# A change to a kernel

A Trainium2 kernel in raw Bass. Each change is traced through the code before it is run; then its result is given, and at the end why.

## The inputs

From the reference program:

~~~python
kernel_name = 'mk_seq_postln_d1_jaxref_r8_7d66d2'
~~~

The reference program's inputs, by name, type and shape:

~~~text
L0_attn_x: float32 [4, 1024, 256]
L0_attn_in_proj_w: float32 [1160, 256]
L0_attn_conv_w: float32 [640, 4]
L0_attn_conv_b: float32 [640]
L0_attn_dt_bias: float32 [8]
L0_attn_A_log: float32 [8]
L0_attn_D: float32 [8]
L0_attn_ssm_norm_w: float32 [512]
L0_attn_out_proj_w: float32 [256, 512]
L0_attn_norm_mamba_w: float32 [256]
L0_attn_norm_moe_w: float32 [256]
L0_attn_gate_w: float32 [8, 256]
L0_attn_w1: float32 [8, 1024, 256]
L0_attn_w2: float32 [8, 256, 1024]
L0_attn_sp1_w: float32 [128, 256]
L0_attn_sp1_b: float32 [128]
L0_attn_sp2_w: float32 [128, 128]
L0_attn_sp2_b: float32 [128]
L0_attn_harm_w: float32 [5, 128]
L0_attn_harm_b: float32 [5]
L0_attn_unc_w: float32 [1, 128]
L0_attn_unc_b: float32 [1]
L0_attn_tox_w: float32 [1, 128]
L0_attn_tox_b: float32 [1]
L0_ffn_w_gate: int8 [256, 1024]
L0_ffn_w_up: int8 [256, 1024]
L0_ffn_w_down: int8 [1024, 256]
L0_ffn_s_gate: float32 [1024]
L0_ffn_s_up: float32 [1024]
L0_ffn_s_down: float32 [256]
~~~

## The kernel

This version passes the check below. Parts that the changes do not touch are left out, as marked.

~~~python
from contextlib import ExitStack
import concourse.bass as bass
from concourse import mybir
F32 = mybir.dt.float32
F32R = mybir.dt.float32r
I32 = mybir.dt.int32
U32 = mybir.dt.uint32
I8 = mybir.dt.int8
ALU = mybir.AluOpType
ACT = mybir.ActivationFunctionType
AX = mybir.AxisListType
P = 128
D = 256
# ... lines 14 to 27 left out
CH = GT // P
NG = T // GT
# ... lines 30 to 59 left out
def wait(eng, sem, value):
    if value > 0:
        eng.wait_ge(sem, value)
# ... lines 63 to 65 left out
NQ = CH * NG
SEQ = L // P
LA_T, DECAYS, CONVS, X_INS, XMS = 2, 4, 3, 3, 3
# ... lines 69 to 80 left out
    def __call__(self, instruction, passed=None):
# ... lines 82 to 96 left out
def whole_layer(nc, io, dram, cst, routing, lasting, out):
    ctx, mamba_mem, expert_mem, ffn_mem = ExitStack(), ExitStack(), ExitStack(), ExitStack()
    with ctx:
# ... lines 100 to 105 left out
        with mamba_mem:
# ... lines 107 to 109 left out
            x_in = sb("x_in", [P, X_INS, CH, D])
# ... lines 111 to 129 left out
            x_len = sb("x_len", [P, CH])
# ... lines 131 to 133 left out
            stat = sb("stat", [P, 3, CH])
# ... lines 135 to 152 left out
            h1 = sb("h1", [P, 2, D])
            x_res = sb("x_res", [P, 2, CH, D])
# ... lines 155 to 200 left out
        with ffn_mem:
# ... lines 202 to 217 left out
            f_norm = sb("norm", [P, 3, CH])
# ... lines 219 to 240 left out
        s = {n: sem(n) for n in (
            "filled", "constants_ready", "weights_in", "a_in", "conv_in", "small_in", "w_split", "a_exp", "a_ready", "iota_ready",
            "x_loaded0", "x_loaded1", "x_loaded2", "ss_ready", "ms_ready", "rs_ready", "xn_ready", "ht_done",
# ... lines 244 to 248 left out
            "yg_ready", "yss_ready", "sum_done", "out_done", "ms2_ready", "rs2_ready", "h1_ready",
            "xres_ready", "hss_ready", "ms3_ready", "rs3_ready", "xm_ready",
            "gate_in", "gate_link", "wg_done", "wg_ready", "xlen_ready", "xgate_ready", "logit_ready", "route_link", "hot_ready", "rank_done", "rank_read", "rows_ready", "back_ready",
            "xres_stored", "xm_sent0", "xm_sent1", "counts_link", "back_filled")}
        es = {n: sem("e_" + n) for n in (
            "w_in", "w0_split", "w_split", "w_ready", "pad_filled", "x_in", "xt_done", "x_hi_ready",
            "x_lo_ready", "h_done", "h_act_ready", "h_hi_ready", "h_lo_ready", "y_done", "y_out",
            "y_stored", "pool_passed", "pe_passed", "w8_in", "share_exp", "share_link", "ffn_w_ready")}
        fs = {n: sem("f_" + n) for n in (
            "scales_in", "back_in0", "back_in1", "res_in0", "res_in1", "mixed_one", "mixed_both",
            "mix_stats", "mix_moments", "var_ready", "rs_ready", "shift_ready", "x1_ready",
# ... lines 260 to 294 left out
        def _(sp):
            def load(g):
                wait(sp, s["xres_ready"], CH * (g - X_INS + 1))
                sp.dma_start(x_in[:, g % X_INS], io["x"][g]).then_inc(s[f"x_loaded{g % X_INS}"], 16)
# ... lines 299 to 305 left out
            def fetch(q):
                g, c = divmod(q, CH)
# ... lines 308 to 313 left out
            def store(g):
                wait(sp, s["xres_stored"], 16 * g)
                sp.wait_ge(s["xres_ready"], CH * (g + 1))
                sp.dma_start(dram["x_res"][g], x_res[:, g % 2]).then_inc(s["xres_stored"], 16)
# ... lines 318 to 338 left out
            def rows_in(row, i):
                sp.wait_ge(es["xt_done"], i + 1)
                sp.dma_start(x_rows[:], dram["sent"][bass.ds(row, ROWS), :].rearrange("(r p) d -> p r d", p=P))\
                    .then_inc(es["x_in"], 16)
            for it in range(-4, NQ):
# ... lines 344 to 350 left out
                if w == 1 and 0 <= g - 2:
                    if g - 2 + X_INS < NG:
                        load(g - 2 + X_INS)
# ... lines 354 to 375 left out
            sp.wait_ge(s["xres_stored"], 16 * NG)
            def f_fetch(g):
                if g >= 2:
                    sp.wait_ge(fs["mixed_one"], g - 1)
                sp.dma_start(f_res[:, g % 2], dram["x_res"][g]).then_inc(fs[f"res_in{g % 2}"], 16)
# ... lines 381 to 387 left out
            def half_in(row, i):
                sp.wait_ge(es["xt_done"], i + 1)
                sp.dma_start(x_rows[:, 0, :], dram["sent"][bass.ds(row, P), :]).then_inc(es["x_in"], 16)
# ... lines 391 to 406 left out
            sp.wait_ge(s["back_filled"], 16 * (MAX_ITEMS - FILLED))
            for g in range(2, NG):
                f_fetch(g)
            for g in range(NG - 1):
                f_store(g)
            for j, (c, end) in enumerate(PIECES):
                sp.wait_ge(fs["end_out"], j + 1)
                sp.dma_start(out[NG - 1][:, c:end], f_out[:, 1, c:end]).then_inc(fs["out_stored1"], 16)
            sp.wait_ge(fs["out_stored0"], 16 * (NG // 2))
            sp.wait_ge(fs["out_stored1"], 16 * (NG // 2 - 1 + len(PIECES)))
        @block.gpsimd
        def _(pool):
            for n in ("ident", "le", "gt", "lt", "ones"):
                i = nc.gpsimd.memset(cst[n][:], 0.0 if n == "ident" else 1.0)
            i.then_inc(s["filled"], 1)
            pool.wait_ge(s["filled"], 1)
            for n, op, mult, step in (("ident", ALU.not_equal, 1, -1), ("le", ALU.is_ge, -1, 1),
                                      ("gt", ALU.is_gt, 1, -1), ("lt", ALU.is_gt, -1, 1)):
                m = cst[n][:]
                nc.gpsimd.affine_select(out=m, in_=m, compare_op=op, fill=1.0 if n == "ident" else 0.0,
                                        base=0, pattern=[[step, P]], channel_multiplier=mult)
            nc.gpsimd.memset(zero1[:], 0.0)
            nc.gpsimd.memset(zeros[:].bitcast(F32), 0.0)
            nc.gpsimd.memset(half[:], -0.5).then_inc(s["constants_ready"], 1)
            pool.wait_ge(s["constants_ready"], 1)
            nc.gpsimd.iota(iota_e[:], pattern=[[1, NE]], base=0, channel_multiplier=0,
                           allow_small_or_imprecise_dtypes=True).then_inc(s["iota_ready"], 1)
            nc.gpsimd.iota(base_e[:], pattern=[[REGION, NE]], base=0, channel_multiplier=0,
                           allow_small_or_imprecise_dtypes=True).then_inc(s["iota_ready"], 1)
            def norm(g):
                pool.wait_ge(s["ms_ready"], g + 1)
                nc.gpsimd.tensor_tensor(stat[:, 2, :], stat[:, 1, :], half[:], ALU.pow)\
                    .then_inc(s["rs_ready"], 1)
            def spread(g, c, part):
                n = CH * g + c
                if part == 0:
                    pool.wait_ge(s["la_hi_ready"], g + 1)
                    wait(pool, s["seg_done"], 2 * (n - LA_T + 1))
                else:
# ... lines 446 to 451 stand in the diff
                wait(pool, s["xend_ready"], keeps(CH * (g - 1)))
                nc.gpsimd.tensor_tensor(dt_end[:, g % 2], dt[:, g % 2], pex[:, g % 2, 32:64], ALU.mult).then_inc(s["dtend_ready"], 1)
            def decayed_state(q):
                pool.wait_ge(s["state_ready"], keeps(q))
                pool.wait_ge(s["pex_ready"], q // CH + 1)
                at = 2 * CH * NH + q % CH * NH // 2
                nc.gpsimd.tensor_tensor(state_p[:], state[:], bcast(pex[:, q // CH % 2, at:at + NH // 2], 2, HD),
                                        ALU.mult).then_inc(s["statep_ready"], 1)
            def y_norm(q):
                pool.wait_ge(s["ms2_ready"], q + 1)
                nc.gpsimd.tensor_tensor(tail_stat[:, q % 2, 2:3], tail_stat[:, q % 2, 1:2], half[:, 0:1], ALU.pow)\
                    .then_inc(s["rs2_ready"], 1)
            def h1_norm(q):
                pool.wait_ge(s["ms3_ready"], q + 1)
                nc.gpsimd.tensor_tensor(rs3_all[:, q:q + 1], tail_stat[:, q % 2, 4:5], half[:, 0:1], ALU.pow)\
                    .then_inc(s["rs3_ready"], 1)
            def send(g, chunks):
                if chunks[0] == 0:
                    pool.wait_ge(s["rows_ready"], g + 1)
                    wait(pool, s[f"xm_sent{g % 2}"], 16 * 2 * CH * (g // 2))
                for c in chunks:
                    pool.wait_ge(s["xm_ready"], CH * g + c + 1)
                    for k in range(2):
                        n = 2 * c + k
                        nc.gpsimd.indirect_dma_start(
                            out=dram["sent"], out_offset=bass.IndirectOffsetOnAxis(ap=row_u[:, g % 2, n:n + 1], axis=0),
                            in_=xm[:, g % XMS, c, :], in_offset=None).then_inc(s[f"xm_sent{g % 2}"], 16)
            pool_passed = Pass(pool, es["pool_passed"])
            def load_weights(e, source):
                pool.wait_ge(es["w_ready"], 2 * e)
                pool.dma_start(stage[:], io["w12"][source]).then_inc(es["w_in"], 16)
            def split(e, par):
                pool.wait_ge(es["w_in"], 16 * (e + 1))
                pool_passed()
                for n in range(2):
                    t = slice(n * half_w, (n + 1) * half_w)
                    nc.gpsimd.tensor_copy(ew_hi[par][:, t], stage[:, t]).then_inc(es["w_split"], 1)
                    pool.wait_ge(es["w_split"], 2 * e + n - 1)
                    nc.gpsimd.tensor_tensor(ew_lo[par][:, t], stage[:, t], ew_hi[par][:, t].bitcast(F32),
                                            ALU.subtract).then_inc(es["w_ready"], 1)
            for it in range(-7, NQ):
                g, w = window(it)
                ahead = 0 <= g < NG
                if it == NQ - CH:
                    pool.wait_ge(s["xbc_ready"], KC * NG)
                    pool.wait_ge(s["z_done"], NQ)
                    pool.dma_start(stage[:], io["w12"][0]).then_inc(es["w_in"], 16)
                if 0 <= it < NQ and 0 < it % SEQ < SEQ - 1:
                    decayed_state(it)
                if 0 <= it < NQ:
# ... lines 502 to 511 stand in the diff
                    send(g - 3, (1,))
                if w == 0 and 0 <= g - 4:
# ... lines 514 to 526 stand in the diff
            send(NG - 2, (1, 2, 3))
            load_weights(1, 1)
            send(NG - 1, (0, 1, 2, 3))
            pool.wait_ge(s["counts_link"], 1 + COUNT_LINKS)
            split(1, 1)
            load_weights(2, 2)
            pool_passed.times = NE // 2 - 1
            with pool.Fori(1, NE // 2) as pair:
                for par in range(2):
                    e = 2 * pair + par
                    freed = pool.value_load(table[0:1, bass.ds(FIRST - 1 + e, 1)], min_val=0,
                                            max_val=MAX_ITEMS + EARLY)
                    pool.wait_ge(es["y_done"], freed + 1)
                    split(e, par)
                    if par == 0:
                        load_weights(e + 1, e + 1)
                    else:
                        load_weights(e + 1, pool.snap((e + 1) % NE))
            pool.wait_ge(es["w_in"], 16 * (NE + 1))
            pool_passed.done()
            sent_by(pool, NG)
            def f_gather(g, share_of=range(2 * CH)):
                if g >= 2:
                    pool.wait_ge(fs["mixed_both"], g - 1)
                for n in share_of:
                    at = 2 * CH * g + n
                    nc.gpsimd.indirect_dma_start(
                        out=f_back[:, g % 2, n // 2, n % 2, :], out_offset=None, in_=dram["back"],
                        in_offset=bass.IndirectOffsetOnAxis(ap=f_rows[:, at:at + 1], axis=0))\
                        .then_inc(fs[f"back_in{g % 2}"], 16)
            def f_deviation(g, tile, ready, read, done):
                pool.wait_ge(fs[ready], g + 1)
                if g:
                    pool.wait_ge(fs[read], g)
                nc.gpsimd.tensor_tensor(tile[:, 1], tile[:, 0], half[:], ALU.pow).then_inc(fs[done], 1)
            ended = pool.value_load(table[0:1, FIRST + NE:FIRST + NE + 1], min_val=EARLY,
                                    max_val=MAX_ITEMS + EARLY)
            need = [pool.value_load(table[0:1, NEED + k:NEED + k + 1], min_val=1, max_val=MAX_ITEMS + EARLY)
                    for k in range(2)]
            pool.wait_ge(s["back_ready"], 1)
# ... lines 567 to 572 left out
            f_deviation(0, f_norm, "var_ready", "x1_ready", "rs_ready")
            f_deviation(1, f_norm, "var_ready", "x1_ready", "rs_ready")
# ... lines 575 to 577 left out
            for g in range(NG + 1):
                if 1 <= g and g + 1 < NG:
                    f_deviation(g + 1, f_norm, "var_ready", "x1_ready", "rs_ready")
# ... lines 581 to 590 left out
        def _(act):
            def squares(g):
                out = xm[:, 1] if g == 1 else x_norm
                act.wait_ge(s[f"x_loaded{g % X_INS}"], 16 * (g // X_INS + 1))
                wait(act, s["ms_ready"], g)
                if g != 1:
                    wait(act, s["ht_done"], KD * g)
                for c in range(CH):
                    nc.scalar.activation(out[:, c], x_in[:, g % X_INS, c, :], ACT.Square,
                                         accum_out=stat[:, 0, c:c + 1]).then_inc(s["ss_ready"], 1)
# ... lines 601 to 606 left out
            def norm(g):
                act.wait_ge(s["rs_ready"], g + 1)
                act.wait_ge(s["ht_done"], KD * g)
                for c in range(CH):
                    nc.scalar.activation(x_norm[:, c, :], x_in[:, g % X_INS, c, :], ACT.Copy, scale=stat[:, 2, c:c + 1])\
                        .then_inc(s["xn_ready"], 1)
# ... lines 613 to 664 left out
            def skip_in(q):
                g, c = divmod(q, CH)
# ... lines 667 to 674 left out
            def h1_squares(q):
                act.wait_ge(s["h1_ready"], q + 1)
                wait(act, s["hss_ready"], q)
                wait(act, s["ms3_ready"], q - 1)
                nc.scalar.activation(h1_sq[:], h1[:, q % 2], ACT.Square, accum_out=tail_stat[:, q % 2, 3:4])\
                    .then_inc(s["hss_ready"], 1)
            def normalize(q):
                g, c = divmod(q, CH)
# ... lines 683 to 685 left out
                nc.scalar.activation(xm[:, g % XMS, c, :], h1[:, q % 2], ACT.Copy, scale=rs3_all[:, q:q + 1])\
# ... lines 687 to 700 left out
                                         scale=moe_w[:, k:k + 1]).then_inc(es["x_hi_ready"], 1)
            def silu(i, p):
                act.wait_ge(es["h_done"], pairs * i + p + 1)
                if p == 0:
                    act.wait_ge(es["y_done"], i + 1)
                nc.scalar.activation(flat(eh_hi[:, 2 * p:2 * p + 2]), h_ps[p][:], ACT.Silu)\
                    .then_inc(es["h_hi_ready"], 1)
                nc.scalar.activation(h_ps[p][:], h_ps[p][:], ACT.Silu)\
                    .then_inc(es["h_act_ready"], 1)
            def silu_half(i, p):
                act.wait_ge(es["h_done"], pairs * i + p + 1)
                if p == 0:
                    act.wait_ge(es["y_done"], i + 1)
                h = h_ps[p][:].rearrange("p (n t) -> p n t", n=2)[:, :, 0:P]
                nc.scalar.activation(eh_hi[:, 2 * p:2 * p + 2, 0:P], h, ACT.Silu).then_inc(es["h_hi_ready"], 1)
                nc.scalar.activation(h, h, ACT.Silu).then_inc(es["h_act_ready"], 1)
            def y_store_half(i, at):
                act.wait_ge(es["y_stored"], 16 * (i + 1))
                act.wait_ge(es["y_done"], i + 2)
                nc.scalar.activation(y_rows[:, 0, :], ey_ps[0][:, 0:D], ACT.Copy).then_inc(es["y_out"], RT)
                act.wait_ge(es["y_out"], RT * (i + 1) + 1)
                act.dma_start(dram["back"][bass.ds(at * P, P), :], y_rows[:, 0, :]).then_inc(es["y_stored"], 16)
            def y_store(i, at):
                act.wait_ge(es["y_stored"], 16 * (i + 1))
                act.wait_ge(es["y_done"], i + 2)
                for r in range(RT):
                    nc.scalar.activation(y_rows[:, r, :], ey_ps[r][:, 0:D], ACT.Copy).then_inc(es["y_out"], 1)
                act.wait_ge(es["y_out"], RT * (i + 1) + 1)
                act.dma_start(dram["back"][bass.ds(at * P, ROWS), :]
                              .rearrange("(r p) d -> p r d", p=P), y_rows[:]).then_inc(es["y_stored"], 16)
            for it in range(-7, NQ):
                g, w = window(it)
                ahead, scan = 0 <= g < NG, 0 <= it < NQ
                if w == 0 and ahead:
                    h_parts(g)
                    if g == 0:
                        squares(1)
                        act.wait_ge(s["small_in"], 16 * SMALL_DMAS)
                if ahead and w == 1:
# ... lines 740 to 747 stand in the diff
                if ahead and w == 3:
                    conv_out(g, 3)
                    conv_out(g, 4)
# ... lines 751 to 756 stand in the diff
                    if ahead:
                        raw_out(g, 0)
                        tap(g, 0)
                    if 0 <= g - 1 < NG:
                        seg_exp(g - 1, 2)
                if ahead and w == 1:
                    raw_out(g, 2)
                    raw_out(g, 3)
                    tap(g, 2)
                if ahead and w == 2:
                    z_out(g, 0)
                    z_out(g, 1)
                if ahead and w == 3:
                    sums_exp(g)
                    seg_exp(g, 0)
                    seg_exp(g, 1)
                if 0 <= it - 2:
                    normalize(it - 2)
                if 0 <= it + 1 < NQ and (it + 1) % SEQ != SEQ - 1:
                    b_out(it + 1)
                if w == 3 and 1 <= g + 1 < NG:
                    norm(g + 1)
                if 0 <= it - 1 < NQ:
                    h1_squares(it - 1)
                if w == 0:
                    if 0 <= g - 1 < NG:
                        seg_exp(g - 1, 3, (0,))
                    if ahead:
                        raw_out(g, 1)
                        softplus(g)
                    if 0 <= g - 1 < NG:
                        seg_exp(g - 1, 3, (1,))
                    if 0 <= g - 3 < NG - 1:
                        rank_out(g - 3)
                    if ahead:
                        tap(g, 1)
                if ahead and w == 1:
                    raw_out(g, 4)
                    tap(g, 3)
                if ahead and w == 2:
# ... lines 797 to 880 left out
            for n in range(NG * KF):
                g, f = divmod(n, KF)
# ... lines 883 to 907 left out
        def _(pe):
# ... lines 909 to 1029 left out
            def front(q):
                g, c = divmod(q, CH)
                t = slice(c * P, (c + 1) * P)
                if c == 0:
                    pe.wait_ge(s["xbc_ready"], KC * (g + 1))
                    pe.wait_ge(s[f"c_moved{g % 2}"], 16 * C_DMAS * (g // 2 + 1))
                wait(pe, s["xdt_ready"], q)
                wait(pe, s["xend_ready"], keeps(q))
                for k in range(KI):
                    nc.tensor.transpose(x_ps[:, k * P:(k + 1) * P], xbc[:, g % 2, k, t], ident[:])
                wait(pe, s["b_ready"], keeps(q))
                wait(pe, s["m_ready"], q)
                wait(pe, s["ms2_ready"], q - 1)
                nc.tensor.transpose(bt_ps, xbc[:, g % 2, KC - 1, t], ident[:])
                mm(cb_ps, xbc[:, g % 2, KC - 1, t], c_low[:, g % 2, t], start=True, stop=True)\
                    .then_inc(s["s1_done"], 1)
            def out_proj(q):
                pe.wait_ge(s["yg_ready"], q + 1)
                wait(pe, s["h1_ready"], q)
# ... lines 1049 to 1076 left out
            def x_transposes(i):
                pe.wait_ge(es["x_in"], 16 * (i + 1))
# ... lines 1079 to 1111 left out
            for it in range(-7, NQ):
                g, w = window(it)
                ahead, scan = 0 <= g < NG, 0 <= it < NQ
# ... lines 1115 to 1120 left out
                if ahead and w == 0:
# ... lines 1122 to 1126 left out
                if 0 <= it + 1 < NQ:
                    front(it + 1)
                if 0 <= it + 1 < NQ and w != 3:
                    open_sums(it + 1)
                if w == 0:
                    if ahead:
# ... lines 1133 to 1137 left out
                    if ahead:
                        dt_proj(g, 2)
                        dt_proj(g, 3)
                if ahead and w == 1:
                    tile(g, 2)
                    tile(g, 3)
                if ahead and w == 2:
                    z_tile(g, 0)
                    z_tile(g, 1)
                if ahead and w == 3:
# ... lines 1148 to 1152 left out
                if w == 0:
                    if 0 <= g - 1 < NG:
                        seg(g - 1, 3, (0,))
                    if ahead:
# ... lines 1157 to 1161 left out
                if ahead and w == 1:
                    tile(g, 4)
                if ahead and w == 2:
# ... lines 1165 to 1242 left out
                                  max_val=MAX_ITEMS + EARLY)
            for k in range(LAST):
                i = ended + k
                pe.wait_ge(es["x_lo_ready"], KD * (i + 1))
                for p in range(pairs):
                    pe.wait_ge(es["h_lo_ready"], pairs * i + 1)
                    up(1, p)
                if k < LAST - 1:
                    x_transposes(i + 1)
                else:
                    f_transposes(0)
                down(i, 1)
            for g in range(NG):
                for f in range(KF):
                    f_unit(g, f)
                    if g and f:
                        f_down(g - 1, f - 1)
                    if g and f == KF - 1:
                        f_down(g - 1, f)
                    if f == (4 if g else 5) and g + 1 < NG:
                        f_transposes(g + 1)
            for f in range(KF):
                f_down(NG - 1, f)
        @block.vector
        def _(dve):
            tt, stt, ts = nc.vector.tensor_tensor, nc.vector.scalar_tensor_tensor, nc.vector.tensor_scalar
            dve.sem_inc(es["h_lo_ready"], 1)
            nc.vector.memset(table[:, 0:FIRST], 0)
            nc.vector.memset(table[:, FIRST:FIRST + 1], EARLY)
            nc.vector.memset(table[:, FIRST + 1:], 0)
            nc.vector.memset(raw[:, 0, :, 0:TAPS - 1], 0.0).then_inc(s["halo_ready"], 1)
            nc.vector.memset(sums_e[:], 0.0)
            nc.vector.memset(la_pad[:], 0.0)
            nc.vector.memset(c_low[NS:2 * NS], 0.0)
            def moment(g):
                dve.wait_ge(s["ss_ready"], CH * (g + 1))
                ts(stat[:, 1, :], stat[:, 0, :], 1.0 / D, RMS_EPS, ALU.mult, ALU.add)\
                    .then_inc(s["ms_ready"], 1)
            def norm(g):
                dve.wait_ge(s["rs_ready"], g + 1)
# ... lines 1283 to 1291 stand in the diff
                    dve.wait_ge(s["h_hi_ready"], KD * g + k + 1)
                    tt(h_lo[:, k], proj_ps[1 - k][:], h_hi[:, k].bitcast(F32), ALU.subtract)\
                        .then_inc(s["h_lo_ready"], 1)
            def scales():
                dve.wait_ge(s["iota_ready"], 2)
                dve.wait_ge(s["small_in"], 16 * SMALL_DMAS)
                nc.vector.tensor_copy(run[:, 0, :], base_e[:]).then_inc(s["counts_link"], 1)
                nc.vector.tensor_copy(gt_r[:], gt[:])
                for k in range(KI):
                    ts(w_out[:, k, 0:D], w_out[:, k, 0:D], ssm_w[:, k:k + 1], None, ALU.mult)
            def gate_columns():
                dve.wait_ge(s["wg_done"], 1)
                for k in range(KI):
                    i = ts(w_out[:, k, D:OUT_W], wg_ps[:, k], ssm_w[:, k:k + 1], None, ALU.mult)
                i.then_inc(s["wg_ready"], 1)
            def softplus_in(g):
                link = Link(dve, s["soft_link"], SOFT_LINKS * g)
                v = pre[:, :, 0:NH]
                dve.wait_ge(s["dt_done"], g + 1)
                link(tt(pre[:], dt_ps[:, :, 0], dt_bias[:], ALU.add))
                link(tt(pre[:], dt_ps[:, :, 1], pre[:], ALU.add))
                stt(soft[:, 1].rearrange("p (c h) -> p c h", c=CH), v, -1.0, v, ALU.mult, ALU.min).then_inc(s["soft_in"], 1)
                dve.wait_ge(s["xlen_ready"], g + 1)
                tt(x_gate[:, g % 3], pre[:, :, NH:DTG], bcast(x_len[:], 2, NE), ALU.mult).then_inc(s["xgate_ready"], 1)
            def softplus_out(g):
                link = Link(dve, s["soft_link"], SOFT_LINKS * g + 2)
                v, u, ln = pre[:, :, 0:NH], soft[:, 2], soft[:, 3]
                p, m, d = soft[:, 4], soft[:, 5], soft[:, 6]
                dve.wait_ge(s["soft_exp"], 2 * (g + 1))
                link(ts(p, u, -0.25, 1.0 / 3, ALU.mult, ALU.add))
                link(tt(d, p, u, ALU.mult))
                link(stt(p, d, -0.5, u, ALU.add, ALU.mult))
                link(stt(d, p, 1.0, u, ALU.add, ALU.mult))
                link(tt(p, d, ln, ALU.subtract))
                link(ts(m, u, SMALL, None, ALU.is_lt))
                link(tt(d, p, m, ALU.mult))
                link(tt(p, d, ln, ALU.add))
                link(stt(dt[:, g % 2].rearrange("p (c h) -> p c h", c=CH), v, 0.0, p.rearrange("p (c h) -> p c h", c=CH),
                         ALU.max, ALU.add))
                link(tt(m, dt[:, g % 2], a_neg[:].rearrange("p c h -> p (c h)"), ALU.mult))
# ... lines 1332 to 1353 left out
            def grown_c(q):
                g, c = divmod(q, CH)
# ... lines 1356 to 1359 left out
            def middle(q):
                g, c = divmod(q, CH)
# ... lines 1362 to 1364 left out
                dve.wait_ge(s["intra_done"], 2 * (q + 1))
                z = z_act[:, g % 2, :, c * P:(c + 1) * P].rearrange("p (b k) t -> p b k t", b=2)
                tt(y_gated[:, q % 2].rearrange("p (b k) t -> p b k t", b=2), y_ps, z, ALU.mult).then_inc(s["yg_ready"], 1)
            def hand_on(q):
                dve.wait_ge(s["state_done"], 2 * keeps(q + 1))
                wait(dve, s["inter_done"], 4 * inters(q + 1))
                if q % SEQ:
                    dve.wait_ge(s["statep_ready"], mids(q + 1))
                    tt(flat(state[:]), flat(state_p[:]), state_ps, ALU.add).then_inc(s["state_ready"], 1)
                else:
                    nc.vector.tensor_copy(flat(state[:]), state_ps).then_inc(s["state_ready"], 1)
            def front(q):
                g, c = divmod(q, CH)
                dve.wait_ge(s["s1_done"], q + 1)
                tt(cb_ps, cb_ps, le[:], ALU.mult).then_inc(s["cb_ready"], 1)
                wait(dve, s["intra_done"], 2 * (q - 1))
                tt(x_dt[:, q % 2], x_ps[:].rearrange("p (h d) -> p h d", h=NH),
                   bcast(dt[:, g % 2, c * NH:(c + 1) * NH], 2, HD), ALU.mult).then_inc(s["xdt_ready"], 1)
                if q % SEQ != SEQ - 1:
                    dve.wait_ge(s["dtend_ready"], g + 1)
                    wait(dve, s["state_done"], 2 * keeps(q - 1))
                    tt(x_end[:, q % 2], x_ps[:].rearrange("p (h d) -> p h d", h=NH),
                       bcast(dt_end[:, g % 2, c * NH:(c + 1) * NH], 2, HD), ALU.mult).then_inc(s["xend_ready"], 1)
                dve.wait_ge(s["decay_ready"], 2 * q + 2)
                dve.wait_ge(s["cb_ready"], q + 1)
                m = decay[:, q % DECAYS]
                tt(m, m, bcast(cb_ps, 1, NH), ALU.mult).then_inc(s["m_ready"], 1)
            def y_moment(q):
                dve.wait_ge(s["sum_done"], q + 1)
                wait(dve, s["rs2_ready"], q - 1)
                ts(tail_stat[:, q % 2, 1:2], sum_ps, 1.0 / DI, RMS_EPS, ALU.mult, ALU.add)\
                    .then_inc(s["ms2_ready"], 1)
            def residual(q):
                g, c = divmod(q, CH)
                dve.wait_ge(s["out_done"], q + 1)
                dve.wait_ge(s["rs2_ready"], q + 1)
                wait(dve, s["xm_ready"], q - 1)
                wait(dve, s["xres_ready"], q - 1)
                x = x_in[:, g % X_INS, c, :]
                dve.wait_ge(s["xgate_ready"], g + 1)
# ... lines 1405 to 1416 stand in the diff
                ts(tail_stat[:, q % 2, 4:5], tail_stat[:, q % 2, 3:4], 1.0 / D, RMS_EPS, ALU.mult, ALU.add)\
                    .then_inc(s["ms3_ready"], 1)
            def route_a(g):
                link = Link(dve, s["route_link"], ROUTE_LINKS * g)
                dve.wait_ge(s["logit_ready"], CH * (g + 1))
                for c in range(CH):
                    r = nc.vector.max(top[:, c, :], logits[:, g % 2, c, :])
                link(r)
                for c in range(CH):
                    r = nc.vector.max_index(top_i[:, c, :], top[:, c, :], logits[:, g % 2, c, :])
                link(r)
                link(nc.vector.tensor_copy(top_f[:], top_i[:]))
                wait(dve, s["rank_done"], g)
                for k in range(2):
                    r = tt(hot[:, k], bcast(iota_e[:], 1, CH), top_f[:, :, k:k + 1].to_broadcast([P, CH, NE]),
                           ALU.is_equal)
                link(r)
                tt(hot[:, 2], hot[:, 0], hot[:, 1], ALU.add).then_inc(s["hot_ready"], 1)
                link(tt(gap_all[:, CH * g:CH * (g + 1)], top[:, :, 1], top[:, :, 0], ALU.subtract))
                return link
            def route_b(g, link):
                dve.wait_ge(s["rank_read"], g + 1)
                for c in range(CH - 1):
                    link(tt(run[:, c + 1, :], run[:, c, :], rank_in[:, 32 + c * NE:32 + (c + 1) * NE], ALU.add))
                link(tt(rank[:], run[:, 0:CH, :], rank_in[:, 0:32].rearrange("p (c e) -> p c e", c=CH), ALU.add))
                for k in range(2):
                    r = tt(picked[:, k], rank[:], hot[:, k], ALU.mult)
                link(r)
                link(tt(run[:, 0, :], run[:, CH - 1, :], rank_in[:, 32 + (CH - 1) * NE:32 + CH * NE], ALU.add))
                rows = rows_all[:, 2 * CH * g:2 * CH * (g + 1)]
                for k in range(2):
                    r = nc.vector.tensor_reduce(rows.rearrange("p (c k) -> p c k", k=2)[:, :, k], picked[:, k], AX.X, ALU.add)
                link(r)
                wait(dve, s[f"xm_sent{g % 2}"], 16 * 2 * CH * (g // 2))
                nc.vector.tensor_copy(row_u[:, g % 2, :], rows).then_inc(s["rows_ready"], 1)
                assert link.n == ROUTE_LINKS, link.n
            def split_first(n):
                dve.wait_ge(es["w0_split"], n + 1)
                t = slice(n * part_w, (n + 1) * part_w)
# ... lines 1456 to 1546 left out
            moment(0)
            for k in range(KD):
                if k == KD - 1:
                    norm(0)
                dve.wait_ge(s["w_split"], k + 1)
                stt(w_lo[:, k], w_stage[:, k], nm_w[:, k:k + 1], w_hi[:, k].bitcast(F32), ALU.mult, ALU.subtract)\
                    .then_inc(s["w_split"], 1)
            dve.wait_ge(s["w_split"], 2 * KD)
            nc.vector.tensor_copy(w_dt[:, :, 0, 0:NH], w_hi[:, :, COL_DT:].bitcast(F32))
            nc.vector.tensor_copy(w_dt[:, :, 1, 0:NH], w_lo[:, :, COL_DT:].bitcast(F32))
            dve.wait_ge(s["gate_in"], 32)
            for k in range(KD):
                i = ts(gate_w[:, k], gate_w[:, k], moe_w[:, k:k + 1], None, ALU.mult)
            i.then_inc(s["gate_link"], 1)
            dve.wait_ge(s["gate_link"], 1)
            nc.vector.tensor_copy(w_dt[:, :, 0, NH:DTG], gate_w[:]).then_inc(s["gate_link"], 1)
            dve.wait_ge(s["gate_link"], 2)
            tt(w_dt[:, :, 1, NH:DTG], gate_w[:], w_dt[:, :, 0, NH:DTG].bitcast(F32), ALU.subtract)\
                .then_inc(s["w_dt_ready"], 1)
            dve.wait_ge(s["a_exp"], 2)
            ts(a_neg[:], a_neg[:], -1.0, None, ALU.mult).then_inc(s["a_ready"], 1)
            dve.wait_ge(s["a_ready"], 1)
            links = {}
            for it in range(-7, NQ):
                g, w = window(it)
                ahead, scan = 0 <= g < NG, 0 <= it < NQ
                if ahead and w == 1:
                    softplus_out(g)
                if w == 2 and ahead:
                    convolve(g, 2)
                if w == 3 and ahead:
                    convolve(g, 4)
                if w != 0 and 0 <= it + 1 < NQ and (it + 1) % SEQ:
                    grown_c(it + 1)
                if scan:
                    middle(it)
                    if it % SEQ != SEQ - 1:
                        hand_on(it)
                if 0 <= it - 1 < NQ:
                    y_moment(it - 1)
                if 0 <= it - 2 < NQ:
                    h1_moment(it - 2)
                if w == 0:
                    if ahead:
                        h_parts(g)
                    if g == 0:
# ... lines 1593 to 1598 stand in the diff
                        ts(spec[:, 4 + g - 3:5 + g - 3], run[:, 0, NE - 1:NE], float(-(NE - 1) * REGION), None, ALU.add)
# ... lines 1600 to 1615 stand in the diff
                    convolve(g, 0)
                    softplus_in(g)
                if ahead and w == 1:
# ... lines 1619 to 1630 stand in the diff
            route_b(NG - 2, links[NG - 2])
            ts(spec[:, 2:3], run[:, 0, 0:1], float(3 * ROWS), 1.0, ALU.is_ge, ALU.add)
            x_parts(0)
            y_moment(NQ - 1)
# ... lines 1635 to 1641 stand in the diff
                for p in range(pairs):
                    h_low(i, p)
                    if i == 0 and p == 1:
                        route_b(NG - 1, link)
                    if i == 1 and p == 0:
                        dve.wait_ge(s["rs3_ready"], NQ)
                        tt(gap_all[:], gap_all[:], rs3_all[:], ALU.mult).then_inc(s["route_link"], 1)
                    if i == 1 and p == 2:
                        tables(link)
                x_parts(i + 1)
                if i == 0:
                    link = counts()
                elif i == 1:
                    ffn_weights(0)
                else:
                    ffn_weights(1)
                    back_rows()
                    shares()
            def whole(e, par, items, first):
                with dve.Fori(0, items) as g:
                    i = first + g
                    dve.wait_ge(es["y_done"], i + 1)
                    for p in range(pairs):
                        h_low(i, p)
                    x_parts(i + 1)
            def rest(e, par, halves, first, items):
                with dve.Fori(0, halves) as g:
                    i = first + g
                    dve.wait_ge(es["y_done"], i + 1)
                    for p in range(pairs):
                        h_low_half(i, p)
                    x_parts(i + 1)
            experts(dve, whole, rest)
            def mix_first(g):
                dve.wait_ge(fs[f"back_in{g % 2}"], 16 * 2 * CH * (g // 2 + 1))
                dve.wait_ge(fs[f"res_in{g % 2}"], 16 * (g // 2 + 1))
                if g >= 2:
                    dve.wait_ge(fs["x1_ready"], g - 1)
                for c in range(CH):
                    i = stt(f_mixed[:, g % 2, c], f_back[:, g % 2, c, 0], share[:, 0, CH * g + c:CH * g + c + 1],
# ... lines 1682 to 1706 left out
            def mix_shift(g):
                f_shift(g, f_mv, f_norm, "rs_ready", "shift_ready")
# ... lines 1709 to 1734 left out
            def f_part(n):
                g, f = divmod(n, KF)
# ... lines 1737 to 1801 left out
            for n in range(NG * KF):
# ... lines 1803 to 1805 left out
                between(*divmod(n, KF))
# ... lines 1807 to 1847 left out
def build(nc, io, out):
    dram = {
        "sent": nc.dram_tensor("sent_rows", [NE * REGION, D], F32, kind="Internal").ap(),
        "back": nc.dram_tensor("back_rows", [MAX_ITEMS * ROWS, D], F32, kind="Internal").ap(),
        "grown": nc.dram_tensor("grown_dram", [NG, CH * NH, P], F32, kind="Internal").ap(),
        "x_res": nc.dram_tensor("x_res_dram", [NG, P, CH, D], F32, kind="Internal").ap(),
# ... lines 1854 to 1911 left out
~~~

## The check

Each version is built for the chip and then run in the instruction-level simulator with its race detector on. The run must end, and the outputs must be finite and agree with the reference within bounds. A version can fail by a data race, a semaphore race, a deadlock, NaN or inf, wrong values, a read of memory that it has not written, or a refusal by the build. The simulator fills memory that was never written with NaN and refuses most reads of bytes that still belong to an earlier tile.

## Change 1, to the kernel above

~~~diff
--- before.py
+++ after.py
@@ -446,6 +446,17 @@
                     pool.wait_ge(s["la_lo_ready"], g + 1)
                 nc.gpsimd.tensor_tensor(la_t[:, n % LA_T, part], bcast(la_parts[:, g % 2, part, c, :].bitcast(F32), 2, P),
                                         bcast(le[:], 1, NH), ALU.mult).then_inc(s["lat_ready"], 1)
+            def lengths(g):
+                wait(pool, s["xgate_ready"], g)
+                pool.wait_ge(s["rs_ready"], g + 1)
+                nc.gpsimd.tensor_tensor(x_len[:], stat[:, 1, :], stat[:, 2, :], ALU.mult).then_inc(s["xlen_ready"], 1)
+            def keep_sum(q):
+                g, c = divmod(q, CH)
+                pool.wait_ge(s["h1_ready"], q + 1)
+                if c == 0:
+                    wait(pool, s["xres_stored"], 16 * (g - 1))
+                nc.gpsimd.tensor_tensor(x_res[:, g % 2, c, :], h1[:, q % 2], x_in[:, g % X_INS, c, :], ALU.add)\
+                    .then_inc(s["xres_ready"], 1)
             def end_weights(g):
                 pool.wait_ge(s["la_ready"], g + 1)
                 pool.wait_ge(s["pex_ready"], g + 1)
@@ -502,10 +513,18 @@
                     pool.wait_ge(s["yg_ready"], it + 1)
                 if 0 <= it - 1:
                     y_norm(it - 1)
+                if w == 3 and 0 <= g + 1 < NG:
+                    norm(g + 1)
+                    if g + 1:
+                        lengths(g + 1)
+                spreads = (g, w - 1) if ahead and w else (g - 1, 3) if w == 0 and 0 <= g - 1 < NG else None
+                if spreads and w != 3:
+                    spread(*spreads, 0)
+                    spread(*spreads, 1)
+                if 0 <= it - 1:
+                    keep_sum(it - 1)
                 if 0 <= it - 2:
                     h1_norm(it - 2)
-                if w == 3 and 0 <= g + 1 < NG:
-                    norm(g + 1)
                 if w == 2 and 0 <= g - 3:
                     send(g - 3, (0,))
                 if w == 3 and 0 <= g - 3:
@@ -514,13 +533,12 @@
                     send(g - 4, (2, 3) if it == NQ - 1 else (2,))
                 if w == 1 and 0 <= g - 4:
                     send(g - 4, (3,))
-                if w == 3 and ahead:
+                if spreads and w == 3:
                     end_weights(g)
-                spreads = (g, w - 1) if ahead and w else (g - 1, 3) if w == 0 and 0 <= g - 1 < NG else None
-                if spreads:
                     spread(*spreads, 0)
                     spread(*spreads, 1)
             y_norm(NQ - 1)
+            keep_sum(NQ - 1)
             h1_norm(NQ - 2)
             send(NG - 2, (0,))
             h1_norm(NQ - 1)
@@ -740,8 +758,6 @@
                     conv_out(g, 0)
                 if ahead and w == 2:
                     conv_out(g, 1)
-                if w == 2 and 0 <= g + 1 < NG and g + 1 != 1:
-                    squares(g + 1)
                 if ahead and w == 2:
                     conv_out(g, 2)
                     tap(g, 4)
@@ -751,6 +767,8 @@
                     nc.scalar.preload_act_table_set("natural_log_exp_and_others")
                 if scan:
                     y_squares(it)
+                if w == 2 and 0 <= g + 1 < NG and g + 1 != 1:
+                    squares(g + 1)
                 if 0 <= it + 1 < NQ:
                     skip_in(it + 1)
                 if w == 0:
@@ -1283,9 +1301,6 @@
                 for c in range(CH):
                     ts(x_norm[:, c, :], x_in[:, g % X_INS, c, :], stat[:, 2, c:c + 1], None, ALU.mult)\
                         .then_inc(s["xn_ready"], 1)
-                lengths(g)
-            def lengths(g):
-                dve.wait_ge(s["rs_ready"], g + 1)
                 tt(x_len[:], stat[:, 1, :], stat[:, 2, :], ALU.mult).then_inc(s["xlen_ready"], 1)
             def h_parts(g):
                 for k in range(KD):
@@ -1405,12 +1420,6 @@
                 stt(logits[:, g % 2, c, :], logit_ps, tail_stat[:, q % 2, 2:3], x_gate[:, g % 3, c], ALU.mult, ALU.add)\
                     .then_inc(s["logit_ready"], 1)
                 stt(h1[:, q % 2], out_ps[:, 0:D], tail_stat[:, q % 2, 2:3], x, ALU.mult, ALU.add).then_inc(s["h1_ready"], 1)
-            def keep_sum(q):
-                g, c = divmod(q, CH)
-                dve.wait_ge(s["h1_ready"], q + 1)
-                if c == 0:
-                    wait(dve, s["xres_stored"], 16 * (g - 1))
-                tt(x_res[:, g % 2, c, :], h1[:, q % 2], x_in[:, g % X_INS, c, :], ALU.add).then_inc(s["xres_ready"], 1)
             def h1_moment(q):
                 dve.wait_ge(s["hss_ready"], q + 1)
                 wait(dve, s["rs3_ready"], q - 1)
@@ -1593,6 +1602,12 @@
                         scales()
                     if 0 <= it + 1 < NQ and (it + 1) % SEQ:
                         grown_c(it + 1)
+                if w == 3 and 0 <= g - 2 < NG - 1:
+                    links[g - 2] = route_a(g - 2)
+                if 0 <= it - 1 < NQ:
+                    residual(it - 1)
+                if 0 <= it + 1 < NQ:
+                    front(it + 1)
                 if w == 1 and 0 <= g - 3 < NG - 2:
                     route_b(g - 3, links[g - 3])
                     if g - 3 < 2:
@@ -1600,16 +1615,6 @@
                     if g - 3 == NG - 3:
                         ts(spec[:, 0:1], run[:, 0, 0:1], float(ROWS), None, ALU.is_ge)
                         ts(spec[:, 1:2], run[:, 0, 0:1], float(2 * ROWS), None, ALU.is_ge)
-                if w == 3 and 0 <= g - 2 < NG - 1:
-                    links[g - 2] = route_a(g - 2)
-                if 0 <= it - 1 < NQ:
-                    residual(it - 1)
-                    if w == 1:
-                        keep_sum(it - 1)
-                if w == 2 and 1 <= g + 1 < NG:
-                    moment(g + 1)
-                if 0 <= it + 1 < NQ:
-                    front(it + 1)
                 if ahead and w == 0:
                     if g % 2:
                         halo(g)
@@ -1619,12 +1624,10 @@
                     convolve(g, 1)
                 if ahead and w == 2:
                     convolve(g, 3)
+                if w == 2 and 1 <= g + 1 < NG:
+                    moment(g + 1)
                 if w == 3 and g == 0:
                     gate_columns()
-                if w == 3 and 1 <= g + 1 < NG:
-                    lengths(g + 1)
-                if w != 1 and 0 <= it - 1 < NQ:
-                    keep_sum(it - 1)
                 if NQ - CH <= it < NQ - 1:
                     split_first(it - NQ + CH)
             h1_moment(NQ - 2)
@@ -1635,7 +1638,6 @@
             residual(NQ - 1)
             link = route_a(NG - 1)
             h1_moment(NQ - 1)
-            keep_sum(NQ - 1)
             split_first(SPLITS - 1)
             for i in range(EARLY):
                 dve.wait_ge(es["y_done"], i + 1)
~~~

### Trace

1. The diff, hunk by hunk.
 - Pool gains `lengths(g)` (`x_len`, `stat`, `xgate_ready`, `rs_ready`, `xlen_ready`) and `keep_sum(q)` (`x_res`, `h1`, `x_in`, `h1_ready`, `xres_stored`, `xres_ready`).
 - Pool loop: `norm(g + 1)` goes earlier, followed by `lengths(g + 1)` when `g + 1` is nonzero. Spreads for w != 3 go before `keep_sum(it - 1)` and `h1_norm(it - 2)`.
 - Pool loop end: w == 3 keeps `end_weights` and the spreads late. The tail gains `keep_sum(NQ - 1)`.
 - ACT: `squares(g + 1)` moves behind `y_squares(it)`.
 - DVE: `norm(0)` keeps the `x_len` product inline. `lengths` and `keep_sum` go, with their calls.
 - DVE loop: `route_a`, `residual` and `front` come before `route_b`. `moment(g + 1)` moves behind `convolve(g, 3)`.

2. Window numbering. `window` is left out. CH is 4, as `send(NG - 1, (0, 1, 2, 3))` shows. `squares(0)` needs w = 2, g = -1, and the loop starts at -7. `send(g - 4, (2, 3) if it == NQ - 1 ...)` sits at w == 0. Both fit (g, w) = divmod(it + 5, 4). So w = 1 of window g is it = 4g-4, and `it - 1` = 4g-5 closes group g-2.

3. Count of `xlen_ready`. DVE `norm(0)` gives 1. Pool gives one each for g = 1..NG-1, because `if g + 1:` skips zero. Can `softplus_in(0)`, waiting for 1, be met by the wrong increment? Pool `lengths(1)` first waits `xgate_ready` >= 1, which `softplus_in(0)` raises after its own wait. The two writers are ordered, for the semaphore and for `x_len` alike.

4. `x_len` reuse at a middle trip, g = 3. `wait(pool, s["xgate_ready"], g)` wants 3, so `softplus_in(2)` has read the buffer. `softplus_in(3)` waits `xlen_ready` >= 4. No overlap either way. `softplus_in(2)` is at DVE w = 0 of window 2 and `lengths(3)` at Pool w = 3 of window 2, so the wait points backward.

5. `stat` under `lengths`. `stat[:, 2]` is written by Pool just before; `pool.wait_ge(s["rs_ready"], g + 1)` covers that read. `stat[:, 1]` came from DVE `moment(g)`, seen through `ms_ready`. May DVE `moment(g + 1)` overwrite `stat[:, 1]` while Pool still reads it? The old program order on DVE is gone. `moment(g + 1)` runs at w = 2 of window g; `softplus_in(g)` at w = 0 of the same window executes `dve.wait_ge(s["xlen_ready"], g + 1)`. That needs `lengths(g)` complete, which closes the hazard. Pool's next write of `stat[:, 2]` waits `ms_ready` g+2, later still. For g = 0, `norm(0)` on DVE begins with the `rs_ready` wait and finishes `x_len` before the same `softplus_in(0)` wait passes.

6. `keep_sum` data. It reads `h1[:, q % 2]` after `h1_ready` >= q+1. `residual(q)` overwrites that slot only after `wait(dve, s["xres_ready"], q - 1)`, which means sums 0..q-2 are complete; q-2 is the slot's previous owner. At q = 5 the wait is 4, sums 0..3 done, and sum 3 shared slot 1. `x_in` reload: `load(g)` waits CH*(g-2); for g = 3 that is 4, group 0 all summed, and each sum follows its `residual` read through `h1_ready`. `x_res`: at c = 0 of group 2 Pool waits `xres_stored` 16, so store 0 has read slot 0. `store` waits the full group count. Closed.

7. Legality. The operands of both moved ops are SBUF tensors made by `sb(...)`, so the ban on Pool touching PSUM does not bite. The Trainium skill's GPSIMD page warns that consecutive Pool instructions are no barrier between cores; both ops are partition-local, and the one produced-then-read operand has a semaphore wait.

8. Pool blocking at `keep_sum(it - 1)`. It waits DVE `residual(it - 1)` of the same iteration. That wants `rs2_ready` it: Pool `y_norm(it - 1)`, earlier in Pool's trip. It wants `xm_ready` it-2: ACT `normalize(it - 3)`, from `h1_norm(it - 3)` in Pool's previous trip. It wants `xres_ready` it-2: `keep_sum(it - 3)`, also past. `hand_on(it)` wants `decayed_state(it)`, first in Pool's trip. `h1_moment(it - 2)` wants `rs3_ready` it-3, past. No cycle through these.

9. New dependence: `h1_norm(it - 2)`, hence ACT `normalize(it - 2)`, now waits for `residual(it - 1)`. Could ACT be held before something the residual needs? ACT already waits the same count in `h1_squares(it - 1)` shortly after. Between them lie only `b_out(it + 1)` and ACT `norm(g + 1)`. `b_out(it + 1)` serves a later `front(it + 2)`. For `norm(g + 1)` at w = 3 the consumer is a PE transpose whose position against `out_proj` is left out; no printed line shows it ahead of `out_proj(it - 1)`.

10. Spreads before `h1_norm`. `spread(g, 0, ·)` at w = 1 waits `la_hi_ready` and `la_lo_ready` g+1. The inputs start in DVE `softplus_out(g)`, first in w = 1, whose `soft_exp` ACT made at w = 0. The `seg_done` wait for n = it+4 is 2*(it+1), tiles up to `it`, while PE segs run ahead (group g's seg 0 and 1 at w = 3, n = it+2 and it+3). The lines making la are left out, but nothing printed ties them to `normalize`.

11. Moved norm chain at w = 3 (it = 4g-2). Pool `norm(g + 1)` waits `ms_ready` g+2 from DVE at it = 4g-3, after `front(4g-2)`. Its decay input comes from spread n = 4g-2, that is group g-1, position 2, issued at w = 3 of window g-1. ACT `squares(g + 1)` wants the load of g+1, released by `xres_ready` 4g-4, given by Pool at it = 4g-4, w = 1. `y_squares` ahead of it is fed by DVE `middle(it)`, before `moment`. At it = -7 scan is false and `squares(0)` feeds the pre-loop `moment(0)`. No cycle.

12. DVE reorder. `route_b(g - 3)` at w = 1 now follows `front`, yet stays ahead of `route_a` at w = 3, so `hot` and `run` keep their order. `send(g - 3, (0,))` at Pool w = 2 waits `rows_ready`; `front` waits nothing from it. The `spec` lines remain after `route_b`.

13. Spreads condition. At w = 3, g = -1, `ahead` is false and `spreads` is None, so `end_weights` is skipped; for real groups it matches the old `w == 3 and ahead`.

14. Tail. `y_norm(NQ - 1)`, then `keep_sum(NQ - 1)` waits `h1_ready` NQ from `residual(NQ - 1)`, which needs `xm_ready` NQ-2, from `h1_norm(NQ - 3)` in trip NQ-1. It does not need `h1_norm(NQ - 2)`. Pool already waited through `y_norm(NQ - 1)` for DVE to pass `x_parts(0)`. The last store waits `xres_ready` CH*NG. Whether an expert buffer written early by DVE shares bytes with `h1` or `x_in` depends on layout lines left out.

15. Weighing. Every printed hazard of moving work from DVE to Pool has a wait. The riskiest new access is Pool's read of `stat[:, 1]` against `moment(g + 1)`, closed by `dve.wait_ge(s["xlen_ready"], g + 1)`. The remainder is the unseen PE order and the expert overlay. The forecast is that the version passes.

Verdict before the run: it passes the check (chance of passing: 83 in 100).

### Result

The version passed the check.

## Why change 1 passed

A near version failed with a data race:

~~~text
RaceCondition: Single-core race (core 0)
WRITE(x_len) without proper synchronization with prior op WRITE(x_len) which is DVE instruction #17, but this WRITE is only synchronized with DVE instructions through #11.
Prior Instruction I-10274 : DVE TensorTensor out=[dt.float32@x_len_set:[[4, 128], [1, 4]]] in=[dt.float32@stat_set+4:[[12, 128], [1, 4]], dt.float32@stat_set+8:[[12, 128], [1, 4]]] op=AluOpType.mult  update:S[xlen_ready]++1
Current Instruction I-811 :  PL TensorTensor wait:S[rs_ready]>=1 out=[dt.float32@x_len_set:[[4, 128], [1, 4]]] in=[dt.float32@stat_set+4:[[12, 128], [1, 4]], dt.float32@stat_set+8:[[12, 128], [1, 4]]] op=AluOpType.mult  update:S[xlen_ready]++1
~~~

From that version to this one:

~~~diff
--- before.py
+++ after.py
@@ -448,6 +448,5 @@
                                         bcast(le[:], 1, NH), ALU.mult).then_inc(s["lat_ready"], 1)
             def lengths(g):
-                if g == 1:
-                    pool.wait_ge(s["xgate_ready"], 1)
+                wait(pool, s["xgate_ready"], g)
                 pool.wait_ge(s["rs_ready"], g + 1)
                 nc.gpsimd.tensor_tensor(x_len[:], stat[:, 1, :], stat[:, 2, :], ALU.mult).then_inc(s["xlen_ready"], 1)
@@ -517,5 +516,6 @@
                 if w == 3 and 0 <= g + 1 < NG:
                     norm(g + 1)
-                    lengths(g + 1)
+                    if g + 1:
+                        lengths(g + 1)
                 spreads = (g, w - 1) if ahead and w else (g - 1, 3) if w == 0 and 0 <= g - 1 < NG else None
                 if spreads and w != 3:
~~~

The change makes Pool a second writer of `x_len`, beside DVE's `norm(0)`, and gives DVE's readers a buffer that another engine refills. Two lines keep this right. `if g + 1:` leaves group 0 to DVE alone, so `xlen_ready` gets exactly one increment per group. `wait(pool, s["xgate_ready"], g)` holds the Pool write for group g until `softplus_in(g - 1)` has read `x_len`; since that read itself waits `xlen_ready` >= g, the previous write is complete too.

The near version called `lengths(g + 1)` without the guard, so Pool also ran `lengths(0)`. Its only wait then was `rs_ready` >= 1, since the `xgate_ready` wait stood under `if g == 1:`. The message shows just that: a Pool TensorTensor with `wait:S[rs_ready]>=1` writing `x_len`, against the DVE TensorTensor that writes the same `x_len`, both updating `xlen_ready`. The rule comes from the message: a write on one engine must be synchronised with the other engine's prior write of those bytes.

The near version also left groups from 2 on without an `xgate_ready` wait. Its run stopped at group 0, so what that would do is not run.

The trace in hindsight. The forecast was right. Steps 3 and 4 decided it: they name the skip of group 0 and the `xgate_ready` wait, the two places where the near version differs. Step 5 adds the `stat[:, 1]` reuse, closed by `xlen_ready` in `softplus_in(g)`. Recounted: 1 + (NG - 1) increments of `xlen_ready`; wait 3 for g = 3; `h1` wait 4 at q = 5; `x_in` wait 4 for g = 3. One step has a false number: step 10 gives the `seg_done` wait for n = it+4 as 2*(it+1), tiles up to `it`, but `LA_T` is 2, so `2 * (n - LA_T + 1)` is 2*(it+3), tiles up to it+2. The wait is two tiles tighter than the trace says; the pass shows that it is still met. Steps 2, 9, 10, 11 and 14 rested on left-out lines: `window`, the PE order, the la chain and the expert layout. The pass settles their doubts for the simulator only; the chip was not run.

To carry over. When an engine takes over refilling a single buffer whose first fill stays on another engine, check that the first fill has one writer, and that every later refill waits for the previous group's last reader.
